# A change to a kernel

A Trainium2 kernel in raw Bass. Each change is traced through the code before it is run; then its result is given, and at the end why.

## The inputs

From the reference program:

~~~python
kernel_name = 'mk_decoder_postln_d1_seqx_r8_44c269'
~~~

The reference program's inputs, by name, type and shape:

~~~text
x: float32 [32, 64, 256]
ctx_512: float32 [32, 64, 64]
L0_attn_Wq: float32 [192, 256]
L0_attn_Wk: float32 [192, 256]
L0_attn_Wv: float32 [384, 256]
L0_attn_Wa: float32 [6, 256]
L0_attn_Wb: float32 [6, 256]
L0_attn_A_log: float32 [6]
L0_attn_dt_bias: float32 [6]
L0_attn_conv_q_w: float32 [192, 1, 4]
L0_attn_conv_k_w: float32 [192, 1, 4]
L0_attn_conv_v_w: float32 [384, 1, 4]
L0_attn_Wg: float32 [384, 256]
L0_attn_norm_w: float32 [64]
L0_attn_Wo: float32 [256, 384]
L0_xattn_q_norm_w: float32 [256]
L0_xattn_k_norm_w: float32 [64]
L0_xattn_w_out: float32 [256, 256]
L0_ffn_wa: float32 [256, 16]
L0_ffn_rg: float32 [16, 256, 128]
L0_ffn_rgb: float32 [16, 128]
L0_ffn_rw1: float32 [16, 256, 128]
L0_ffn_rb1: float32 [16, 128]
L0_ffn_rw2: float32 [16, 128, 256]
L0_ffn_rb2: float32 [16, 256]
L0_ffn_sg: float32 [2, 256, 128]
L0_ffn_sgb: float32 [2, 128]
L0_ffn_sw1: float32 [2, 256, 128]
L0_ffn_sb1: float32 [2, 128]
L0_ffn_sw2: float32 [2, 128, 256]
L0_ffn_sb2: float32 [2, 256]
~~~

## The kernel

This version passes the check below. Parts that the changes do not touch are left out, as marked.

~~~python
from contextlib import ExitStack
import numpy as np
import concourse.bass as bass
from concourse import mybir
F32 = mybir.dt.float32
BF16 = mybir.dt.bfloat16
U32 = mybir.dt.uint32
ALU = mybir.AluOpType
ACT = mybir.ActivationFunctionType
AXX = mybir.AxisListType.X
B, T, D = 32, 64, 256
NTOK = B * T
P = 128
NT = NTOK // P
KD = D // P
H, DK, DV = 6, 32, 64
HH = H // 2
KR = HH * DK
HV = H * DV
KSZ = 4
GT = 512
NG = NTOK // GT
SPG = GT // P
# ... lines 24 to 28 left out
NGATE = HV + 2 * H
NH, NKV, HD = 16, 4, 16
# ... lines 31 to 36 stand in the diff
C_ID = 0
# ... lines 38 to 44 left out
C_VM = C_KM + 8
# ... lines 46 to 52 stand in the diff
    f = np.arange(P)[None, :]
    t = np.arange(T)[None, :]
# ... lines 55 to 64 left out
    inv = (1.0 / np.float32(10000.0) ** (np.arange(0, HD, 2, dtype=np.float32) / np.float32(HD))).astype(np.float32)
    fr = np.outer(np.arange(T, dtype=np.float32), inv)
    emb = np.concatenate([fr, fr], -1)
    sign = np.where(np.arange(HD) < HD // 2, -1.0, 1.0)
# ... lines 69 to 74 stand in the diff
R_QN = R_DT + H
R_KN = R_QN + D
NROW = R_KN + CKV
W_TAP = 0
W_NORM = W_TAP + NCH * KSZ
W_GB = W_NORM + 1
W_B1 = W_GB + NE
NCOL = W_B1 + NE
def at(count):
    return count + HEAD
def alone(eng):
    eng.nop(nofuse=True)
def over(ap, axis, n):
    ap = ap.unsqueeze(axis)
# ... lines 89 to 95 stand in the diff
        engine_sems = {"pe": [], "act": [], "dve": [], "pool": []}
        def counted(engine, name):
            s = ctx.enter_context(nc.semaphore(name))
            engine_sems[engine].append(s)
            return s
        def dma_sem(name):
            return ctx.enter_context(nc.semaphore(name))
        def start_counts(eng, name):
            for s in engine_sems[name]:
# ... lines 105 to 127 stand in the diff
        small = sb("small", 8 * NT * H)
        work = sb("work", 12 * 1024)
        ident = consts[:, C_ID:C_ID + P]
        tmask = consts[:, C_TM:C_TM + T]
        ps = ctx.enter_context(nc.psum_tensor("ps", [P, 8, 512], F32))
        x3 = xn[:].rearrange("p (n d) -> p n d", d=D)
        xT3 = xT[:].rearrange("p (k n) -> p k n", k=KD)
        wc3 = wc[:].rearrange("p (k c) -> p k c", k=KD)
# ... lines 136 to 142 left out
        T_G, T_C, T_NK, T_RQ, T_A, T_B = range(6)
# ... lines 144 to 155 stand in the diff
        s_out = [dma_sem(f"out_done{u}") for u in range(2)]
        s_unit_in = [dma_sem(f"unit_in{u}") for u in range(2)]
        s_idb = counted("dve", "bf16_masks_ready")
# ... lines 159 to 244 left out
        s_w0 = counted("pe", "block_solves_ready")
# ... lines 246 to 251 left out
        s_og = counted("dve", "gated_ready")
# ... lines 253 to 263 left out
        s_rsd = counted("dve", "layernorm_scale_ready")
# ... lines 265 to 318 left out
        s_x2c = counted("dve", "second_layernorm_rows_kept")
        s_bn2 = counted("dve", "second_layernorm_stats_step")
        s_rqa = counted("act", "query_scale_act_step")
        s_rqd = counted("dve", "query_scale_ready")
# ... lines 323 to 351 stand in the diff
        s_lg = counted("pe", "router_logits_ready")
        s_el = counted("act", "router_exponentials_ready")
        s_rt = counted("dve", "routing_step")
# ... lines 355 to 358 left out
        s_acc0 = counted("dve", "outputs_started")
        s_h = counted("pe", "hidden_ready")
        s_ge = counted("act", "gate_branch_ready")
        s_yy = counted("dve", "hidden_product_ready")
        s_eo = counted("pe", "expert_output_ready")
        s_eot = counted("pe", "expert_output_tile_ready")
        s_ac = counted("dve", "expert_output_added")
        s_bn3 = counted("dve", "last_layernorm_stats_step")
# ... lines 367 to 377 stand in the diff
            sp.dma_start(consts[:], consts_d).then_inc(s_cst, 16)
            sp.dma_start(colp[:], col_d).then_inc(s_cst, 16)
# ... lines 380 to 386 stand in the diff
            sp.dma_start(wo3, wo_d.rearrange("(k p) c -> p k c", k=3)).then_inc(s_wo, 16)
# ... lines 388 to 394 stand in the diff
                    sp.wait_ge(s_rs, at(n + 1))
# ... lines 396 to 430 left out
            with sp.Fori(0, NT // 2) as i:
                for u in range(2):
# ... lines 433 to 435 left out
                    for z in range(2):
# ... lines 437 to 451 stand in the diff
                    sp.wait_ge(s_ob, at(n + 1))
# ... lines 453 to 464 stand in the diff
                pe.wait_ge(s_xs, at(g + 1))
                alone(pe)
                for m in range(SPG):
                    pe.wait_ge(s_gev, at(SPG * g + m - 1))
# ... lines 469 to 505 left out
                for m in range(SPG):
                    mm = pe.transpose(ps[:, 6, m * P:(m + 1) * P], ssb[:, m * P:(m + 1) * P], ident)
                mm.then_inc(s_sst, 1)
# ... lines 509 to 515 stand in the diff
                    n = 2 * i + u
# ... lines 517 to 519 left out
                    pe.matmul(ps[:, u, 0:H * T], consts[:, C_LTRI:C_LTRI + P],
# ... lines 521 to 603 left out
            with pe.Fori(0, NT // 2) as i:
# ... lines 605 to 653 left out
                for u in range(2):
                    n = 2 * i + u
                    pe.wait_ge(s_ove, at(n + 1))
                    alone(pe)
# ... lines 658 to 664 stand in the diff
                    pe.wait_ge(s_x2, at(n + 1))
# ... lines 666 to 671 left out
                for u in range(2):
# ... lines 673 to 676 left out
                    for k in range(KD):
# ... lines 678 to 683 stand in the diff
                    pe.wait_ge(s_cs, at(n + 1))
                    pe.wait_ge(s_cte, at(n - 1))
                    alone(pe)
                    pe.transpose(ps[0:NE, u, 0:P], combs[:, u, :], ident).then_inc(s_ct, 1)
                for u in range(2):
                    n = 2 * i + u
                    pe.wait_ge(s_cte, at(n + 1))
                    pe.wait_ge(s_acc0, at(n - 1))
# ... lines 692 to 726 stand in the diff
            act.wait_ge(s_cst, 48)
            with act.Fori(0, NG) as g:
# ... lines 729 to 813 left out
            with act.Fori(0, NT // 2) as i:
# ... lines 815 to 827 left out
                for u in range(2):
                    n = 2 * i + u
                    for f in range(2):
                        act.wait_ge(s_pt, at(2 * n + f + 1))
                        act.wait_ge(s_pv, at(n - 1))
                        act.activation(probT[:, u, f, :], ps[:, 6 + f, :], ACT.Copy).then_inc(s_pte, 1)
                for u in range(2):
# ... lines 835 to 837 left out
                    act.activation(oT[:, u].rearrange("p f n -> p (f n)"), ps[:, u, 0:D], ACT.Copy).then_inc(s_ove, 1)
            act.wait_ge(s_mv2, at(NT))
            act.activation(sd2, mv2[:, :, 1], ACT.Sqrt, bias=eps).then_inc(s_ln2a, 1)
            with act.Fori(0, NT // 2) as i:
                for u in range(2):
# ... lines 843 to 846 left out
                    act.activation(x2Ts[:, u], src, ACT.Copy)
                    act.activation(x2T3[:, :, bass.ds(n * P, P)], src, ACT.Copy).then_inc(s_x2e, 1)
                for u in range(2):
                    n = 2 * i + u
# ... lines 851 to 871 stand in the diff
                    act.wait_ge(s_bn3, at(2 * n + 2))
                    act.wait_ge(s_ri3, at(n - 1))
                    act.activation(sd3[:, u, :], mv3[:, u, 1:2], ACT.Sqrt, bias=eps).then_inc(s_sd3, 1)
        @block.vector
# ... lines 876 to 883 stand in the diff
                    r = ROWS[j]
# ... lines 885 to 924 left out
            with dve.Fori(0, NT // 2) as i:
                for u in range(2):
                    n = 2 * i + u
                    dve.wait_ge(s_kmm, at(n - 1))
                    for f in range(2):
                        ins = dve.tensor_tensor(blk[0:KR, u, f, 1], over(arena[0:KR, bass.ds(n * P + f * NTOK, P)], 1, HH),
# ... lines 931 to 933 left out
                    dve.tensor_tensor(est[:, u], est[:, u], over(small[:, bass.ds(n * H + T_C * NT * H, H)], 2, T),
                                      ALU.mult).then_inc(s_ec, 1)
# ... lines 936 to 940 left out
                    dve.tensor_tensor(rst[:, u].rearrange("p (f h) t -> p f (h t)", f=2), prod[:, :, 0], e2,
# ... lines 942 to 948 stand in the diff
            dve.wait_ge(s_kd, at(1))
            dve.tensor_reduce(rk, ksq.rearrange("p (n c) -> p n c", c=CKV), AXX, ALU.add).then_inc(s_kd, 1)
# ... lines 951 to 953 left out
            dve.tensor_tensor(ctx3, ctx3, over(rk, 2, CKV), ALU.mult).then_inc(s_kd, 1)
            dve.wait_ge(s_blk_in, 16 * 12)
# ... lines 956 to 962 stand in the diff
                    dve.wait_ge(s_z, at(n + 1))
                    dve.tensor_tensor(wsol[:, u, :], wsol[:, u, :], ps[:, 4 + u, 0:HV], ALU.subtract).then_inc(s_w2, 1)
                for u in range(2):
# ... lines 966 to 969 left out
                    dve.tensor_tensor(og[:, u, :], ps[:, 6 + u, 0:HV], sgr[:, u, :], ALU.mult).then_inc(s_og, 1)
                for u in range(2):
# ... lines 972 to 974 left out
                    dve.tensor_reduce(ms[:, u, :], osq[:, u, :].rearrange("p (h t) -> p h t", h=H), AXX,
                                      ALU.add).then_inc(s_ms, 1)
# ... lines 977 to 1005 left out
            with dve.Fori(0, NT // 2) as i:
# ... lines 1007 to 1026 left out
                for u in range(2):
# ... lines 1028 to 1030 left out
                    row = xn[:, bass.ds(n * D, D)]
# ... lines 1032 to 1044 left out
            with dve.Fori(0, NT // 2) as i:
                for u in range(2):
                    n = 2 * i + u
                    row = xn[:, bass.ds(n * D, D)]
                    dve.wait_ge(s_x2t, at(n - 1))
                    dve.wait_ge(s_x2c, at(n - 1))
                    dve.tensor_scalar(x2s[:, u, :], row, mv2_flat[:, bass.ds(2 * n, 1)], sd2[:, bass.ds(n, 1)],
                                      ALU.subtract, ALU.mult).then_inc(s_x2, 1)
                    dve.wait_ge(s_x2, at(n + 1))
                    alone(dve)
                    dve.tensor_copy(row, x2s[:, u, :]).then_inc(s_x2c, 1)
            steps = [0]
            def routed(ins):
                ins.then_inc(s_rt, 1)
                steps[0] += 1
                dve.wait_ge(s_rt, at(steps[0]))
# ... lines 1061 to 1065 left out
            for k, sel in enumerate((pick, pick2)):
                routed(dve.tensor_reduce(best[:, k], left, AXX, ALU.max))
                routed(dve.tensor_tensor(lower, left, over(best[:, k], 2, E), ALU.is_lt))
                routed(dve.scalar_tensor_tensor(lower, lower, 64.0, iota, ALU.mult, ALU.add))
                routed(dve.tensor_reduce(best[:, 2], lower, AXX, ALU.min))
                routed(dve.tensor_tensor(sel, iota, over(best[:, 2], 2, E), ALU.is_equal))
# ... lines 1072 to 1117 stand in the diff
                    row = xn[:, bass.ds(n * D, D)]
                    dve.wait_ge(s_ob, at(n - 1))
                    alone(dve)
                    dve.bn_stats(bn3[:, u, :], row).then_inc(s_bn3, 1)
                    dve.wait_ge(s_bn3, at(2 * n + 1))
                    alone(dve)
                    dve.bn_aggr(mv3[:, u, :], bn3[:, u, :]).then_inc(s_bn3, 1)
                for u in range(2):
                    n = 2 * i + u
                    row = xn[:, bass.ds(n * D, D)]
                    dve.wait_ge(s_sd3, at(n + 1))
                    dve.reciprocal(ri3[:, u, :], sd3[:, u, :]).then_inc(s_ri3, 1)
                    dve.wait_ge(s_ri3, at(n + 1))
                    dve.wait_ge(s_out[u], 16 * i + 16)
                    dve.tensor_scalar(ob[:, u, :], row, mv3[:, u, 0:1], ri3[:, u, :],
                                      ALU.subtract, ALU.mult).then_inc(s_ob, 1)
        @block.gpsimd
        def _(pool):
# ... lines 1136 to 1151 left out
            with pool.Fori(0, NT // 2) as i:
                for u in range(2):
# ... lines 1154 to 1158 left out
                    for f in range(2):
                        ins = pool.tensor_tensor(blk[0:KR, u, f, 0],
# ... lines 1161 to 1207 left out
            with pool.Fori(0, NT // 2) as i:
                for u in range(2):
# ... lines 1210 to 1215 left out
                    row = xn[:, bass.ds(n * D, D)]
                    pool.tensor_tensor(qt1[:, u, :], row, rope_q[0], ALU.mult)
                    for z in range(2):
                        ins = pool.tensor_tensor(qt2[:, u, :].rearrange(halves, h=NH, z=2)[:, :, z],
# ... lines 1220 to 1223 left out
                    pool.tensor_tensor(qr[:, u, :], qt1[:, u, :], qt2[:, u, :], ALU.add).then_inc(s_qr, 1)
                    pool.wait_ge(s_vin[u], 32 * (i + 1))
                    pool.wait_ge(s_pv, at(n - 1))
                    for s in range(2):
                        ins = pool.tensor_tensor(vblk[:, u, s].rearrange("p g (z c) -> p g z c", z=2),
# ... lines 1229 to 1232 left out
                for u in range(2):
# ... lines 1234 to 1236 left out
                    for f in range(2):
# ... lines 1238 to 1249 stand in the diff
    from concourse.bass_utils import run_bass_kernel_spmd as _run
    a = {k: _np.asarray(v) for k, v in inputs.items()}
    x = _np.ascontiguousarray(a["x"]).reshape(NTOK, D)
    wq, wk, wv = a["L0_attn_Wq"], a["L0_attn_Wk"], a["L0_attn_Wv"]
    cat = _np.concatenate
# ... lines 1255 to 1259 left out
    col[:, W_GB:W_GB + NE] = cat([a["L0_ffn_rgb"], a["L0_ffn_sgb"]]).T
    col[:, W_B1:W_B1 + NE] = cat([a["L0_ffn_rb1"], a["L0_ffn_sb1"]]).T
    row = cat([a["L0_attn_A_log"], a["L0_attn_dt_bias"], a["L0_xattn_q_norm_w"], a["L0_xattn_k_norm_w"]])
# ... lines 1263 to 1275 stand in the diff
    for name in arrays:
        arrays[name] = _np.ascontiguousarray(arrays[name], dtype=_np.float32)
        args.append(nc.dram_tensor(name + "_dram", arrays[name].shape, F32, kind="ExternalInput").ap())
    out = nc.dram_tensor("out_dram", (NTOK, D), F32, kind="ExternalOutput").ap()
# ... lines 1280 to 1282 left out
~~~

## The check

Each version is built for the chip and then run in the instruction-level simulator with its race detector on. The run must end, and the outputs must be finite and agree with the reference within bounds. A version can fail by a data race, a semaphore race, a deadlock, NaN or inf, wrong values, a read of memory that it has not written, or a refusal by the build. The simulator fills memory that was never written with NaN and refuses most reads of bytes that still belong to an earlier tile. The race detector takes semaphore waits and drains, with what follows from them, as order. Queue order serves between TensorE's matmuls and transposes, except in the row-tile case below; on another engine it does not order a compute instruction's write after an earlier compute instruction's read, whatever the distance. It also counts as data races, when nothing orders them, two engines on one PSUM bank and 32-partition quadrant, reads included; two matmuls from different row tiles of one tiling mode into one bank and quadrant; and two Pool instructions in which different Q7 cores both read or both write the same 16 partitions, the cores being counted from each operand's start partition. A wait on an engine's compute instruction covers its earlier compute instructions. Most reads of SBUF or PSUM bytes last written under another tensor's name are refused, padding included.

## Change 1, to the kernel above

~~~diff
--- before.py
+++ after.py
@@ -31,6 +31,8 @@
 CKV = NKV * HD
 E, SH, F = 16, 2, 128
 NE = E + SH
+NSLOT = 48
+EW = 2 * KD * F + D
 BL = 32
 HEAD = 16
 NEG = -1e30
@@ -46,7 +48,11 @@
 C_COS = C_VM + 32
 C_SIN = C_COS + HD
 C_IOTA = C_SIN + HD
-NCONST = C_IOTA + NE
+C_K128 = C_IOTA + NE
+C_TILE = C_K128 + NT
+C_PRE = C_TILE + NSLOT
+C_ONE = C_PRE + P
+NCONST = C_ONE + P
 def constants():
     c = np.zeros((P, NCONST), np.float32)
     p = np.arange(P)[:, None]
@@ -69,6 +75,10 @@
     c[:, C_COS:C_COS + HD] = np.tile(np.cos(emb), (2, 1))
     c[:, C_SIN:C_SIN + HD] = np.tile(np.sin(emb) * sign, (2, 1))
     c[:, C_IOTA:C_IOTA + NE] = np.arange(NE)[None, :]
+    c[:, C_K128:C_K128 + NT] = P * np.arange(NT)[None, :]
+    c[:, C_TILE:C_TILE + NSLOT] = np.arange(NSLOT)[None, :]
+    c[:, C_PRE:C_PRE + P] = p < f
+    c[:, C_ONE:C_ONE + P] = 1.0
     return c
 R_ALOG = 0
 R_DT = R_ALOG + H
@@ -89,7 +99,7 @@
     shape = list(ap.shape)
     shape[axis] = n
     return ap.to_broadcast(shape)
-def build(nc, xt_d, x_d, ctx_d, consts_d, row_d, col_d, wc_d, wg_d, wo_d, wout_d, wa_d, wexp_d, b2_d, out_d):
+def build(nc, xt_d, x_d, ctx_d, consts_d, row_d, col_d, wc_d, wg_d, wo_d, wout_d, wa_d, wexp_d, b2_d, bias_d, out_d):
     with ExitStack() as ctx:
         def sb(name, cols, dt=F32):
             return ctx.enter_context(nc.sbuf_tensor(name, [P, cols], dt))
@@ -105,23 +115,33 @@
                 eng.sem_inc(s, HEAD)
         scores_dr = nc.dram_tensor("scores_dr", [NT, P, H * T], F32, kind="Internal").ap()
         attend_dr = nc.dram_tensor("attend_dr", [NT, P, H * T], F32, kind="Internal").ap()
+        bias_dr = nc.dram_tensor("bias_dr", [3, E * 2 * F], BF16, kind="Internal").ap()
+        slots_dr = nc.dram_tensor("slots_dr", [(NSLOT + 4) * P, D], F32, kind="Internal").ap()
+        expert_dr = nc.dram_tensor("expert_dr", [NSLOT * P, D], F32, kind="Internal").ap()
         inverse_dr = nc.dram_tensor("inverse_dr", [2, 2, B, HH * BL * BL], F32, kind="Internal").ap()
+        BPC = E * 2 * F // P
         consts = sb("consts", NCONST)
         rowp = sb("rowp", NROW)
         colp = sb("colp", NCOL)
         idb = sb("idb", P, BF16)
+        onesb = sb("onesb", P, BF16)
         negb = sb("negb", 2 * T, BF16)
         xT = sb("xT", KD * NTOK)
         xn = sb("xn", NT * D)
         arena = sb("arena", 4 * NTOK)
-        vt = sb("vt", NT * HV)
-        sg = sb("sg", NT * HV)
+        vsg = sb("vsg", 2 * NT * HV)
+        vt = vsg[:, 0:NT * HV]
+        sg = vsg[:, NT * HV:2 * NT * HV]
         ab = sb("ab", NT * 2 * H)
         wc = sb("wc", KD * NCHAN)
         wg = sb("wg", KD * NGATE)
         wo = sb("wo", 3 * D)
         wout = sb("wout", KD * D)
         ctxn = sb("ctxn", NT * CKV)
+        zero = sb("zero", D)
+        brow = sb("brow", E * 2 * F, BF16)
+        bsp = sb("bsp", 3 * BPC)
+        bsb = sb("bsb", 3 * BPC, BF16)
         krope = sb("krope", NT * CKV)
         ropes = sb("ropes", 2 * D + 2 * CKV)
         n2 = sb("n2", NT * 2 * H)
@@ -144,12 +164,10 @@
         stats = small[:, 6 * NT * H:7 * NT * H]
         rq_tab = small[:, 7 * NT * H:7 * NT * H + NT]
         s_cst = dma_sem("constants_in")
-        s_wc = dma_sem("conv_weights_in")
-        s_wg = dma_sem("gate_weights_in")
+        s_wg = dma_sem("projection_weights_in")
         s_wo = dma_sem("out_weights_in")
         s_xt = [dma_sem(f"xt_in{g}") for g in range(NG)]
-        s_xn = dma_sem("x_in")
-        s_ctx = dma_sem("context_in")
+        s_xn = dma_sem("x_and_context_in")
         s_sc_out = [dma_sem(f"scores_out{u}") for u in range(2)]
         s_blk_in = dma_sem("blocks_in")
         s_inv_out = dma_sem("inverse_out")
@@ -323,29 +341,69 @@
         s_ln2a = counted("act", "second_layernorm_deviation_ready")
         s_ln2d = counted("dve", "second_layernorm_scale_ready")
         x2T3 = xT3
-        wbuf = vt[:, 0:2 * 768].rearrange("p (u c) -> p u c", u=2)
-        hbuf = vt[:, 1536:1536 + 2 * GT].rearrange("p (u c) -> p u c", u=2)
-        ybf = vt[:, 2560:2560 + 2 * GT].rearrange("p (u c) -> p u c", u=2)
-        x2s = vt[:, 3584:3584 + 2 * D].rearrange("p (u c) -> p u c", u=2)
-        x2Ts = vt[:, 4096:4096 + 2 * D].rearrange("p (u k n) -> p u k n", u=2, k=KD)
+        wres = vsg
+        wsh = work[:, 7768:7768 + SH * EW].rearrange("p (u c) -> p u c", u=SH)
+        hbuf = arena[:, 0:2 * GT].rearrange("p (u c) -> p u c", u=2)
+        ybf = arena[:, 1024:1024 + 2 * GT].rearrange("p (u c) -> p u c", u=2)
+        x2s = arena[:, 2048:2048 + 2 * D].rearrange("p (u c) -> p u c", u=2)
+        x2Ts = arena[:, 2560:2560 + 2 * D].rearrange("p (u k n) -> p u k n", u=2, k=KD)
         wab = sb("wab", KD * E)
         b2s = sb("b2s", D)
         def route(k):
-            return sg[:, k * NT * E:(k + 1) * NT * E].rearrange("p (n e) -> p n e", e=E)
-        elog, aff, lower, pick, pick2, spare = (route(k) for k in range(6))
-        elog_flat = sg[:, 0:NT * E]
-        comb_flat = sg[:, 2048:2048 + NT * NE]
-        best = sg[:, 6 * NT * E:6 * NT * E + 8 * NT].rearrange("p (k n) -> p k n", k=8)
-        comb = sg[:, 2048:2048 + NT * NE].rearrange("p (n e) -> p n e", e=NE)
-        combs = sg[:, 2400:2400 + 2 * NE].rearrange("p (u e) -> p u e", u=2)
-        combT = sg[:, 2448:2448 + 2 * P].rearrange("p (u n) -> p u n", u=2)
-        ob = sg[:, 2816:2816 + 2 * D].rearrange("p (u c) -> p u c", u=2)
-        bn3 = sg[:, 3328:3340].rearrange("p (u c) -> p u c", u=2)
-        mv3 = sg[:, 3340:3344].rearrange("p (u c) -> p u c", u=2)
-        sd3 = sg[:, 3344:3346].rearrange("p (u c) -> p u c", u=2)
-        ri3 = sg[:, 3346:3348].rearrange("p (u c) -> p u c", u=2)
+            return arena[:, 3072 + k * NT * E:3072 + (k + 1) * NT * E].rearrange("p (n e) -> p n e", e=E)
+        elog, aff, lower, pick, pick2, spare, chosen, cum, cum2, slot = (route(k) for k in range(10))
+        elog_flat = arena[:, 3072:3072 + NT * E]
+        best = arena[:, 5632:5632 + 8 * NT].rearrange("p (k n) -> p k n", k=8)
+        w_flat = arena[:, 5632 + 5 * NT:5632 + 7 * NT]
+        byexp = arena[:, 5760:5760 + 8 * E].rearrange("p (k e) -> p k e", k=8)
+        comb_flat = arena[:, 5888:5888 + NT * NE]
+        comb = comb_flat.rearrange("p (n e) -> p n e", e=NE)
+        combs = arena[:, 6176:6176 + 2 * NE].rearrange("p (u e) -> p u e", u=2)
+        combT = arena[:, 6212:6212 + 2 * P].rearrange("p (u n) -> p u n", u=2)
+        by_tile = arena[:, 6468:6468 + NSLOT * E].rearrange("p (j e) -> p j e", e=E)
+        expert_f = arena[:, 7236:7236 + NSLOT]
+        bn3 = arena[:, 7284:7296].rearrange("p (u c) -> p u c", u=2)
+        mv3 = arena[:, 7296:7300].rearrange("p (u c) -> p u c", u=2)
+        sd3 = arena[:, 7300:7302].rearrange("p (u c) -> p u c", u=2)
+        ri3 = arena[:, 7302:7304].rearrange("p (u c) -> p u c", u=2)
+        ob = arena[:, 7304:7304 + 2 * D].rearrange("p (u c) -> p u c", u=2)
+        slots_i = sb("slots_i", 2 * NT, U32)
+        idxs = sb("idxs", 2 * 8, U32)
+        expert_i = sb("expert_i", NSLOT, U32)
+        W4 = 4
+        xg = work[:, 0:W4 * D].rearrange("p (v c) -> p v c", v=W4)
+        xgT = work[:, 1024:1024 + W4 * D].rearrange("p (v k n) -> p v k n", v=W4, k=KD)
+        geb = work[:, 2048:2048 + W4 * F].rearrange("p (v c) -> p v c", v=W4)
+        yhb = work[:, 2560:2560 + W4 * F].rearrange("p (v c) -> p v c", v=W4)
+        yTb = work[:, 3072:3072 + W4 * F].rearrange("p (v c) -> p v c", v=W4)
+        yob = work[:, 3584:3584 + W4 * D].rearrange("p (v c) -> p v c", v=W4)
+        xst = work[:, 9304:9304 + 2 * 4 * D].rearrange("p (b c) -> p b c", b=2)
+        got = vsg[:, 0:2 * 8 * D].rearrange("p (b k c) -> p b k c", b=2, k=8)
+        s_zero_in = dma_sem("slots_cleared")
+        s_brow = dma_sem("biases_in_then_parts_out_then_rows_in")
+        s_wr = dma_sem("routed_weights_in")
+        s_scat = [dma_sem(f"rows_scattered{b}") for b in range(2)]
+        s_xg = [dma_sem(f"slot_rows_in{v}") for v in range(W4)]
+        s_yout = [dma_sem(f"slot_rows_out{v}") for v in range(W4)]
+        s_got = [dma_sem(f"expert_rows_in{b}") for b in range(2)]
+        s_bs = counted("dve", "bias_parts_ready")
+        s_mask = counted("dve", "chosen_experts_ready")
+        s_pre = counted("pe", "prefix_counts_ready")
+        s_comb = counted("dve", "combine_weights_ready")
+        s_slots = counted("dve", "slots_ready")
+        s_xst = counted("act", "rows_staged")
+        s_ix = counted("pool", "slot_numbers_staged")
+        s_xgt = counted("pe", "slot_rows_turned")
+        s_xge = counted("act", "slot_rows_turned_in_sbuf")
+        s_hh = counted("pe", "slot_hidden_ready")
+        s_gg = counted("act", "slot_gate_ready")
+        s_yh = counted("dve", "slot_product_ready")
+        s_yt = counted("pe", "slot_product_turned")
+        s_yte = counted("dve", "slot_product_turned_in_sbuf")
+        s_yo = counted("pe", "slot_output_ready")
+        s_yoe = counted("act", "slot_output_in_sbuf")
+        s_f1 = counted("dve", "expert_rows_added")
         s_rw = dma_sem("router_weights_in")
-        s_we = [dma_sem(f"expert_weights_in{u}") for u in range(2)]
         s_x2 = counted("dve", "second_layernorm_done")
         s_x2t = counted("pe", "tokens_turned")
         s_x2e = counted("act", "tokens_turned_in_sbuf")
@@ -367,11 +425,12 @@
         s_sd3 = counted("act", "last_layernorm_deviation_ready")
         s_ri3 = counted("dve", "last_layernorm_scale_ready")
         s_ob = counted("dve", "output_rows_ready")
-        ROUTE_STEPS = 21
         UIN = 1 + 2 + 8
         block = ctx.enter_context(nc.Block())
         @block.sync
         def _(sp):
+            for v in range(W4):
+                sp.sem_inc(s_yout[v], 16)
             for u in range(2):
                 sp.sem_inc(s_out[u], 16)
                 sp.sem_inc(s_sc_out[u], 16)
@@ -380,7 +439,7 @@
             sp.dma_start(rowp[:], row_d.partition_broadcast(P)).then_inc(s_cst, 16)
             sp.dma_start(xT3[:, :, 0:GT], xt_d.rearrange("(k p) n -> p k n", k=KD)[:, :, 0:GT]).then_inc(s_xt[0], 16)
             sp.dma_start(wg3, wg_d.rearrange("(k p) c -> p k c", k=KD)).then_inc(s_wg, 16)
-            sp.dma_start(wc3, wc_d.rearrange("(k p) c -> p k c", k=KD)).then_inc(s_wc, 16)
+            sp.dma_start(wc3, wc_d.rearrange("(k p) c -> p k c", k=KD)).then_inc(s_wg, 16)
             for g in range(1, NG):
                 sp.dma_start(xT3[:, :, g * GT:(g + 1) * GT],
                              xt_d.rearrange("(k p) n -> p k n", k=KD)[:, :, g * GT:(g + 1) * GT]).then_inc(s_xt[g], 16)
@@ -388,7 +447,15 @@
             sp.dma_start(wout3, wout_d.rearrange("(k p) c -> p k c", k=KD)).then_inc(s_wo, 16)
             sp.dma_start(x3, x_d.rearrange("(n p) d -> p n d", p=P)).then_inc(s_xn, 16)
             sp.dma_start(ctxn[:].rearrange("p (n c) -> p n c", c=CKV),
-                         ctx_d.rearrange("(n p) c -> p n c", p=P)).then_inc(s_ctx, 16)
+                         ctx_d.rearrange("(n p) c -> p n c", p=P)).then_inc(s_xn, 16)
+            sp.dma_start(bsp[:, 0:BPC], bias_d).then_inc(s_brow, 16)
+            sp.wait_ge(s_bs, at(1))
+            for j in range(NSLOT + 4):
+                sp.dma_start(slots_dr[j * P:(j + 1) * P], zero[:]).then_inc(s_zero_in, 16)
+            sp.wait_ge(s_bs, at(6))
+            sp.dma_start(bias_dr.rearrange("k (p c) -> p k c", p=P), bsb[:].rearrange("p (k c) -> p k c", k=3)).then_inc(s_brow, 16)
+            sp.wait_ge(s_brow, 32)
+            sp.dma_start(brow[0:3, :], bias_dr).then_inc(s_brow, 16)
             with sp.Fori(0, NT // 2) as i:
                 for u in range(2):
                     n = 2 * i + u
@@ -437,15 +504,28 @@
                         sp.dma_start(vdup[64 * z:64 * z + 64, u],
                                      ctx_d.rearrange("(n s k) c -> n k s c", s=2, k=T)[bass.ds(n, 1)]
                                      .rearrange("n k s c -> (n k) s c")).then_inc(s_vin[u], 16)
-            sp.wait_ge(s_w0, at(NT))
+            sp.wait_ge(s_og, at(NT))
+            sp.wait_ge(s_rsd, at(NT))
+            for e in range(0, E, 4):
+                sp.dma_start(wres[:, e * EW:(e + 4) * EW].rearrange("p (e c) -> p e c", e=4),
+                             wexp_d[e:e + 4].rearrange("e p c -> p e c")).then_inc(s_wr, 16)
+            sp.dma_start(wsh, wexp_d[E:NE].rearrange("e p c -> p e c")).then_inc(s_rw, 16)
             sp.dma_start(wab[:].rearrange("p (k e) -> p k e", k=KD),
                          wa_d.rearrange("(k p) e -> p k e", k=KD)).then_inc(s_rw, 16)
             sp.dma_start(b2s[0:NE, :], b2_d).then_inc(s_rw, 16)
-            with sp.Fori(0, NE // 2) as i:
-                for u in range(2):
-                    e = 2 * i + u
-                    sp.wait_ge(s_eo, at(4 * (e - 1)))
-                    sp.dma_start(wbuf[:, u, :], wexp_d[bass.ds(e, 1)].rearrange("e p c -> p (e c)")).then_inc(s_we[u], 16)
+            for b in range(2):
+                sp.wait_ge(s_scat[b], 16 * NT)
+            for v in range(W4):
+                sp.dma_start(xg[:, v, :], slots_dr[v * P:(v + 1) * P]).then_inc(s_xg[v], 16)
+            with sp.Fori(0, NSLOT // W4) as i:
+                for v in range(W4):
+                    j = W4 * i + v
+                    sp.wait_ge(s_xgt, at(j + 1))
+                    sp.dma_start(xg[:, v, :], slots_dr[bass.ds((j + W4) * P, P)]).then_inc(s_xg[v], 16)
+                for v in range(W4):
+                    j = W4 * i + v
+                    sp.wait_ge(s_yoe, at(j + 1))
+                    sp.dma_start(expert_dr[bass.ds(j * P, P)], yob[:, v, :]).then_inc(s_yout[v], 16)
             with sp.Fori(0, NT // 2) as i:
                 for u in range(2):
                     n = 2 * i + u
@@ -453,12 +533,13 @@
                     sp.dma_start(out_d[bass.ds(n * P, P)], ob[:, u, :]).then_inc(s_out[u], 16)
             for u in range(2):
                 sp.wait_ge(s_out[u], 16 * (NT // 2) + 16)
+            for v in range(W4):
+                sp.wait_ge(s_xg[v], 16 * (NSLOT // W4 + 1))
         @block.tensor
         def _(pe):
             start_counts(pe, "pe")
             pe.wait_ge(s_cst, 48)
-            pe.wait_ge(s_wg, 16)
-            pe.wait_ge(s_wc, 16)
+            pe.wait_ge(s_wg, 32)
             for g in range(NG):
                 pe.wait_ge(s_xt[g], 16)
             with pe.Fori(0, NG) as g:
@@ -509,7 +590,7 @@
             pe.wait_ge(s_n2, at(NG))
             pe.wait_ge(s_gev, at(NT))
             pe.wait_ge(s_conv, at(NCH * NG))
-            pe.wait_ge(s_idb, at(2))
+            pe.wait_ge(s_idb, at(3))
             alone(pe)
             with pe.Fori(0, NT // 2) as i:
                 for u in range(2):
@@ -658,7 +739,7 @@
                     for k in range(KD):
                         mm = pe.matmul(ps[:, u, D:2 * D], oT[:, u, k, :], wout3[:, k, :], start=(k == 0), stop=(k == KD - 1))
                     mm.then_inc(s_xp, 1)
-            pe.wait_ge(s_rw, 32)
+            pe.wait_ge(s_rw, 48)
             with pe.Fori(0, NT // 2) as i:
                 for u in range(2):
                     n = 2 * i + u
@@ -678,6 +759,11 @@
                         mm = pe.matmul(ps[:, 2 + u, 0:E], x2Ts[:, u, k, :], wab[:, k * E:(k + 1) * E],
                                        start=(k == 0), stop=(k == KD - 1))
                     mm.then_inc(s_lg, 1)
+            pe.wait_ge(s_mask, at(1))
+            pe.matmul(ps[:, 6, 0:NT * E], consts[:, C_PRE:C_PRE + P], chosen.rearrange("p n e -> p (n e)"),
+                      start=True, stop=True)
+            pe.matmul(ps[:, 7, 0:NT * E], consts[:, C_ONE:C_ONE + P], chosen.rearrange("p n e -> p (n e)"),
+                      start=True, stop=True).then_inc(s_pre, 1)
             with pe.Fori(0, NT // 2) as i:
                 for u in range(2):
                     n = 2 * i + u
@@ -692,35 +778,71 @@
                     alone(pe)
                     pe.matmul(ps[:, 2 + u, 0:D], combT[0:NE, u, :], b2s[0:NE, :], start=True, stop=True).then_inc(s_b2, 1)
             pe.wait_ge(s_acc0, at(NT))
-            alone(pe)
-            with pe.Fori(0, NE // 2) as i:
-                for k in range(2 * NG + 1):
-                    if k < 2 * NG:
-                        u, g = divmod(k, NG)
-                        m = 2 * NG * i + k
-                        if g == 0:
-                            pe.wait_ge(s_we[u], 16 * (i + 1))
-                        pe.wait_ge(s_yy, at(m - 1))
-                        alone(pe)
+            def shared_expert(u):
+                for g in range(NG + 1):
+                    m = NG * u + g
+                    if g < NG:
+                        if m >= 2:
+                            pe.wait_ge(s_yy, at(m - 1))
                         for w in range(2):
                             for c in range(KD):
                                 o = w * KD * F + c * F
-                                mm = pe.matmul(ps[:, 2 * w + k % 2, :], wbuf[:, u, o:o + F], x2T3[:, c, g * GT:(g + 1) * GT],
+                                mm = pe.matmul(ps[:, 2 * w + g % 2, :], wsh[:, u, o:o + F], x2T3[:, c, g * GT:(g + 1) * GT],
                                                start=(c == 0), stop=(c == KD - 1))
                         mm.then_inc(s_h, 1)
-                    if k > 0:
-                        u, g = divmod(k - 1, NG)
-                        m = 2 * NG * i + k - 1
+                    if g > 0:
+                        m = NG * u + g - 1
                         pe.wait_ge(s_yy, at(m + 1))
-                        alone(pe)
                         for t in range(SPG):
-                            pe.wait_ge(s_ac, at(SPG * (m - 1) + t + 1))
-                            alone(pe)
-                            mm = pe.matmul(ps[:, 4 + t, 0:D], ybf[:, (k - 1) % 2, t * P:(t + 1) * P],
-                                           wbuf[:, u, 2 * KD * F:2 * KD * F + D], start=True, stop=True)
+                            if m > 0:
+                                pe.wait_ge(s_ac, at(SPG * (m - 1) + t + 1))
+                            mm = pe.matmul(ps[:, 4 + t, 0:D], ybf[:, (g - 1) % 2, t * P:(t + 1) * P],
+                                           wsh[:, u, 2 * KD * F:EW], start=True, stop=True)
                             if t < SPG - 1:
                                 mm.then_inc(s_eot, 1)
                         mm.then_inc(s_eo, 1)
+            shared_expert(0)
+            pe.wait_ge(s_ac, at(NT))
+            pe.wait_ge(s_yy, at(NG))
+            pe.wait_ge(s_wr, 64)
+            pe.wait_ge(s_brow, 48)
+            pe.wait_ge(s_slots, at(1))
+            with pe.Fori(0, NSLOT // W4) as i:
+                for v in range(W4):
+                    j = W4 * i + v
+                    pe.wait_ge(s_xg[v], 16 * (i + 1))
+                    pe.wait_ge(s_yte, at(j - W4 + 1))
+                    alone(pe)
+                    for k in range(KD):
+                        mm = pe.transpose(ps[:, 2 * v, k * P:(k + 1) * P], xg[:, v, k * P:(k + 1) * P], ident)
+                    mm.then_inc(s_xgt, 1)
+                which = []
+                for v in range(W4):
+                    j = W4 * i + v
+                    e = pe.value_load(expert_i[0:1, bass.ds(j, 1)], min_val=0, max_val=E - 1)
+                    which.append(e)
+                    pe.wait_ge(s_xge, at(j + 1))
+                    pe.wait_ge(s_yoe, at(j - W4 + 1))
+                    alone(pe)
+                    h = ps[:, 2 * v + 1, 0:2 * F]
+                    pe.matmul(h, onesb[0:3, :], brow[0:3, bass.ds(e * (2 * F), 2 * F)], start=True, stop=False)
+                    for k in range(KD):
+                        mm = pe.matmul(h, xgT[:, v, k, :],
+                                       wres[:, bass.ds(e * EW + k * 2 * F, 2 * F)], start=False, stop=(k == KD - 1))
+                    mm.then_inc(s_hh, 1)
+                for v in range(W4):
+                    j = W4 * i + v
+                    pe.wait_ge(s_yh, at(j + 1))
+                    alone(pe)
+                    pe.transpose(ps[:, 2 * v, 2 * P:3 * P], yhb[:, v, :], ident).then_inc(s_yt, 1)
+                for v in range(W4):
+                    j = W4 * i + v
+                    pe.wait_ge(s_yte, at(j + 1))
+                    alone(pe)
+                    pe.matmul(ps[:, 2 * v + 1, D:2 * D], yTb[:, v, :], wres[:, bass.ds(which[v] * EW + 2 * KD * F, D)],
+                              start=True, stop=True).then_inc(s_yo, 1)
+            pe.wait_ge(s_yoe, at(NSLOT))
+            shared_expert(1)
         @block.scalar
         def _(act):
             start_counts(act, "act")
@@ -851,21 +973,44 @@
                     act.wait_ge(s_lg, at(n + 1))
                     alone(act)
                     act.activation(elog_flat[:, bass.ds(n * E, E)], ps[:, 2 + u, 0:E], ACT.Exp, scale=-1.0).then_inc(s_el, 1)
+            act.wait_ge(s_x2c, at(NT))
+            with act.Fori(0, NT // 8) as i:
+                for b in range(2):
+                    act.wait_ge(s_scat[b], 128 * i + 16)
+                    alone(act)
+                    act.activation(xst[:, b, :], xn[:, bass.ds((2 * i + b) * 4 * D, 4 * D)], ACT.Copy).then_inc(s_xst, 1)
             with act.Fori(0, NT // 2) as i:
                 for u in range(2):
                     n = 2 * i + u
                     act.wait_ge(s_ct, at(n + 1))
                     act.wait_ge(s_b2, at(n - 1))
                     act.activation(combT[0:NE, u, :], ps[0:NE, u, 0:P], ACT.Copy).then_inc(s_cte, 1)
-            with act.Fori(0, NE // 2) as i:
-                for k in range(2 * NG):
-                    m = 2 * NG * i + k
-                    e = 2 * i + k // NG
+            def shared_expert(u):
+                for g in range(NG):
+                    m = NG * u + g
                     act.wait_ge(s_h, at(m + 1))
-                    act.wait_ge(s_yy, at(m - 1))
-                    alone(act)
-                    act.activation(hbuf[:, k % 2, :], ps[:, k % 2, :], ACT.Gelu,
-                                   bias=colp[:, bass.ds(e + W_GB, 1)]).then_inc(s_ge, 1)
+                    if m >= 2:
+                        act.wait_ge(s_yy, at(m - 1))
+                    act.activation(hbuf[:, g % 2, :], ps[:, g % 2, :], ACT.Gelu,
+                                   bias=colp[:, E + u + W_GB:E + u + W_GB + 1]).then_inc(s_ge, 1)
+            shared_expert(0)
+            with act.Fori(0, NSLOT // W4) as i:
+                for v in range(W4):
+                    j = W4 * i + v
+                    act.wait_ge(s_xgt, at(j + 1))
+                    act.wait_ge(s_hh, at(j - W4 + 1))
+                    act.activation(xgT[:, v].rearrange("p k n -> p (k n)"), ps[:, 2 * v, 0:D], ACT.Copy).then_inc(s_xge, 1)
+                for v in range(W4):
+                    j = W4 * i + v
+                    act.wait_ge(s_hh, at(j + 1))
+                    act.wait_ge(s_yh, at(j - W4 + 1))
+                    act.activation(geb[:, v, :], ps[:, 2 * v + 1, 0:F], ACT.Gelu).then_inc(s_gg, 1)
+                for v in range(W4):
+                    j = W4 * i + v
+                    act.wait_ge(s_yo, at(j + 1))
+                    act.wait_ge(s_yout[v], 16 * i + 16)
+                    act.activation(yob[:, v, :], ps[:, 2 * v + 1, D:2 * D], ACT.Copy).then_inc(s_yoe, 1)
+            shared_expert(1)
             with act.Fori(0, NT // 2) as i:
                 for u in range(2):
                     n = 2 * i + u
@@ -876,8 +1021,18 @@
         def _(dve):
             start_counts(dve, "dve")
             dve.wait_ge(s_cst, 48)
+            dve.memset(zero[:], 0.0).then_inc(s_bs, 1)
+            dve.memset(onesb[:], 1.0).then_inc(s_idb, 1)
             dve.tensor_copy(idb[:], ident).then_inc(s_idb, 1)
             dve.tensor_copy(negb[:], consts[:, C_NEG:C_NEG + 2 * T]).then_inc(s_idb, 1)
+            dve.wait_ge(s_brow, 16)
+            for k in range(3):
+                if k > 0:
+                    dve.wait_ge(s_bs, at(2 * k))
+                    dve.tensor_tensor(bsp[:, k * BPC:(k + 1) * BPC], bsp[:, (k - 1) * BPC:k * BPC],
+                                      bsb[:, (k - 1) * BPC:k * BPC], ALU.subtract).then_inc(s_bs, 1)
+                    dve.wait_ge(s_bs, at(2 * k + 1))
+                dve.tensor_copy(bsb[:, k * BPC:(k + 1) * BPC], bsp[:, k * BPC:(k + 1) * BPC]).then_inc(s_bs, 1)
             with dve.Fori(0, NG) as g:
                 for j in range(NCH):
                     m = NCH * g + j
@@ -942,7 +1097,7 @@
                                       ALU.mult).then_inc(s_rs, 1)
                     dve.tensor_tensor(ast[:, u].rearrange("p (f h) t -> p f (h t)", f=2), prod[:, :, 1], e2,
                                       ALU.mult).then_inc(s_as, 1)
-            dve.wait_ge(s_ctx, 16)
+            dve.wait_ge(s_xn, 32)
             dve.memset(eps, 1e-5).then_inc(s_zero, 1)
             dve.memset(eps16, HD * 1e-5).then_inc(s_zero, 1)
             dve.tensor_tensor(ksq, ctxn[:], ctxn[:], ALU.mult).then_inc(s_kd, 1)
@@ -956,7 +1111,7 @@
             invert(dve, s_invd, 0, 2, tmp_d)
             dve.wait_ge(s_as, at(NT))
             dve.memset(ps[:, 4:6, :], 0.0).then_inc(s_zero, 1)
-            dve.wait_ge(s_xn, 16)
+            dve.wait_ge(s_xn, 32)
             with dve.Fori(0, NT // 2) as i:
                 for u in range(2):
                     n = 2 * i + u
@@ -1072,46 +1227,99 @@
                 if k == 0:
                     routed(dve.scalar_tensor_tensor(spare, sel, -4.0, left, ALU.mult, ALU.add))
                     left = spare
+            dve.tensor_tensor(chosen, pick, pick2, ALU.add).then_inc(s_mask, 1)
+            dve.wait_ge(s_pre, at(1))
+            routed(dve.tensor_copy(slot, ps[:, 6, 0:NT * E].rearrange("p (n e) -> p n e", e=E)))
+            routed(dve.tensor_copy(cum, ps[:, 7, 0:NT * E].rearrange("p (n e) -> p n e", e=E)))
+            routed(dve.tensor_tensor(slot, slot, cum, ALU.subtract))
+            def running_sum(a, b, n):
+                d = 1
+                while d < n:
+                    dve.tensor_copy(b[:, 0:d], a[:, 0:d])
+                    routed(dve.tensor_tensor(b[:, d:n], a[:, d:n], a[:, 0:n - d], ALU.add))
+                    a, b, d = b, a, 2 * d
+                return a
+            upto = running_sum(cum, cum2, NT)
+            routed(dve.tensor_tensor(slot, slot, upto, ALU.add))
+            routed(dve.tensor_tensor(spare, over(upto[:, NT - 1], 2, NT), over(consts[:, C_K128:C_K128 + NT], 1, E), ALU.is_gt))
+            routed(dve.tensor_reduce(byexp[:, 0], spare, AXX, ALU.add))
+            routed(dve.tensor_copy(byexp[:, 1], byexp[:, 0]))
+            last = running_sum(byexp[:, 1], byexp[:, 2], E)
+            routed(dve.tensor_tensor(byexp[:, 3], last, byexp[:, 0], ALU.subtract))
+            routed(dve.tensor_scalar(byexp[:, 3], byexp[:, 3], float(P), None, ALU.mult))
+            routed(dve.tensor_tensor(slot, slot, over(byexp[:, 3], 1, NT), ALU.add))
+            for k, sel in enumerate((pick, pick2)):
+                routed(dve.tensor_tensor(lower, sel, slot, ALU.mult))
+                routed(dve.tensor_reduce(best[:, 3 + k], lower, AXX, ALU.add))
+                routed(dve.tensor_copy(slots_i[:].rearrange("p (n k) -> p n k", k=2)[:, :, k], best[:, 3 + k]))
+            routed(dve.tensor_tensor(by_tile, over(last, 1, NSLOT), over(consts[:, C_TILE:C_TILE + NSLOT], 2, E), ALU.is_le))
+            routed(dve.tensor_reduce(expert_f, by_tile, AXX, ALU.add))
+            routed(dve.tensor_scalar(expert_f, expert_f, float(E - 1), None, ALU.min))
+            dve.tensor_copy(expert_i[:], expert_f).then_inc(s_slots, 1)
             routed(dve.tensor_tensor(best[:, 3], best[:, 0], best[:, 1], ALU.add))
             routed(dve.reciprocal(best[:, 4], best[:, 3]))
             for k, sel in enumerate((pick, pick2)):
                 routed(dve.tensor_tensor(best[:, 5 + k], best[:, k], best[:, 4], ALU.mult))
                 routed(dve.tensor_tensor(sel, sel, over(best[:, 5 + k], 2, E), ALU.mult))
-            routed(dve.memset(comb, 1.0))
-            routed(dve.tensor_tensor(comb[:, :, 0:E], pick, pick2, ALU.add))
+            dve.wait_ge(s_mask, at(1))
+            dve.tensor_tensor(comb[:, :, 0:E], pick, pick2, ALU.add).then_inc(s_comb, 1)
+            dve.memset(comb[:, :, E:NE], 1.0).then_inc(s_comb, 1)
             dve.wait_ge(s_x2c, at(NT))
             with dve.Fori(0, NT // 2) as i:
                 for u in range(2):
                     n = 2 * i + u
                     row = xn[:, bass.ds(n * D, D)]
                     dve.wait_ge(s_b2, at(n + 1))
+                    dve.wait_ge(s_xst, at(NT // 4))
                     dve.scalar_tensor_tensor(row, row, 2.0, ps[:, 2 + u, 0:D], ALU.mult, ALU.add).then_inc(s_acc0, 1)
-            with dve.Fori(0, NE // 2) as i:
-                def add_outputs(k):
-                    g = k % NG
-                    m = 2 * NG * i + k
-                    e = 2 * i + k // NG
-                    for t in range(SPG):
-                        n = SPG * g + t
-                        if t < SPG - 1:
-                            dve.wait_ge(s_eot, at(3 * m + t + 1))
-                        else:
-                            dve.wait_ge(s_eo, at(m + 1))
-                        dve.wait_ge(s_ac, at(2 * NG * SPG * i + k * SPG + t - NG * SPG + 1))
-                        row = xn[:, n * D:(n + 1) * D]
-                        dve.scalar_tensor_tensor(row, ps[:, 4 + t, 0:D], comb_flat[:, bass.ds(e + n * NE, 1)], row,
-                                                 ALU.mult, ALU.add).then_inc(s_ac, 1)
-                for k in range(2 * NG + 1):
-                    if k < 2 * NG:
-                        m = 2 * NG * i + k
-                        e = 2 * i + k // NG
+            def shared_expert(u):
+                for g in range(NG + 1):
+                    if g < NG:
+                        m = NG * u + g
                         dve.wait_ge(s_ge, at(m + 1))
-                        dve.wait_ge(s_eo, at(m - 1))
-                        dve.scalar_tensor_tensor(ybf[:, k % 2, :], ps[:, 2 + k % 2, :], colp[:, bass.ds(e + W_B1, 1)],
-                                                 hbuf[:, k % 2, :], ALU.add, ALU.mult).then_inc(s_yy, 1)
-                    if k > 0:
-                        add_outputs(k - 1)
-            dve.wait_ge(s_ac, at(NE * NT))
+                        if m >= 2:
+                            dve.wait_ge(s_eo, at(m - 1))
+                        dve.scalar_tensor_tensor(ybf[:, g % 2, :], ps[:, 2 + g % 2, :], colp[:, E + u + W_B1:E + u + W_B1 + 1],
+                                                 hbuf[:, g % 2, :], ALU.add, ALU.mult).then_inc(s_yy, 1)
+                    if g > 0:
+                        m = NG * u + g - 1
+                        for t in range(SPG):
+                            n = SPG * (g - 1) + t
+                            if t < SPG - 1:
+                                dve.wait_ge(s_eot, at(3 * m + t + 1))
+                            else:
+                                dve.wait_ge(s_eo, at(m + 1))
+                            if u > 0:
+                                dve.wait_ge(s_ac, at(n + 1))
+                            row = xn[:, n * D:(n + 1) * D]
+                            dve.tensor_tensor(row, ps[:, 4 + t, 0:D], row, ALU.add).then_inc(s_ac, 1)
+            dve.wait_ge(s_acc0, at(NT))
+            shared_expert(0)
+            with dve.Fori(0, NSLOT // W4) as i:
+                for v in range(W4):
+                    j = W4 * i + v
+                    dve.wait_ge(s_gg, at(j + 1))
+                    dve.wait_ge(s_yt, at(j - W4 + 1))
+                    dve.tensor_tensor(yhb[:, v, :], ps[:, 2 * v + 1, F:2 * F], geb[:, v, :], ALU.mult).then_inc(s_yh, 1)
+                for v in range(W4):
+                    j = W4 * i + v
+                    dve.wait_ge(s_yt, at(j + 1))
+                    dve.wait_ge(s_yo, at(j - W4 + 1))
+                    dve.tensor_copy(yTb[:, v, :], ps[:, 2 * v, 2 * P:3 * P]).then_inc(s_yte, 1)
+            shared_expert(1)
+            dve.wait_ge(s_ac, at(2 * NT))
+            with dve.Fori(0, NT // 8) as i:
+                for b in range(2):
+                    dve.wait_ge(s_got[b], 128 * (i + 1))
+                    for t in range(4):
+                        n = 8 * i + 4 * b + t
+                        row = xn[:, bass.ds(n * D, D)]
+                        for k in range(2):
+                            if k > 0:
+                                dve.wait_ge(s_f1, at(2 * n + 1))
+                            dve.scalar_tensor_tensor(row, got[:, b, 2 * t + k, :], w_flat[:, bass.ds(n + k * NT, 1)], row,
+                                                     ALU.mult, ALU.add).then_inc(s_f1, 1)
+            dve.wait_ge(s_f1, at(2 * NT))
             with dve.Fori(0, NT // 2) as i:
                 for u in range(2):
                     n = 2 * i + u
@@ -1238,12 +1446,40 @@
                         ins = pool.tensor_tensor(kblk[:, u, f], over(kqT[:, u, 0, f, :], 1, 8),
                                                  over(consts[:, C_KM:C_KM + 8], 2, P), ALU.mult)
                     ins.then_inc(s_kb, 1)
-            pool.wait_ge(s_rt, at(ROUTE_STEPS))
+            pool.wait_ge(s_slots, at(1))
+            pool.wait_ge(s_zero_in, 16 * (NSLOT + 4))
+            with pool.Fori(0, NT // 8) as i:
+                for b in range(2):
+                    pool.wait_ge(s_scat[b], 128 * i)
+                    pool.tensor_copy(idxs[:, 8 * b:8 * b + 8], slots_i[:, bass.ds((2 * i + b) * 8, 8)]).then_inc(s_ix, 1)
+                    pool.wait_ge(s_xst, at(2 * i + b + 1))
+                    pool.wait_ge(s_ix, at(2 * i + b + 1))
+                    alone(pool)
+                    for c in range(8):
+                        pool.indirect_dma_start(
+                            out=slots_dr, out_offset=bass.IndirectOffsetOnAxis(ap=idxs[:, 8 * b + c:8 * b + c + 1], axis=0),
+                            in_=xst[:, b, c // 2 * D:(c // 2 + 1) * D], in_offset=None).then_inc(s_scat[b], 16)
+            pool.wait_ge(s_comb, at(2))
             with pool.Fori(0, NT // 2) as i:
                 for u in range(2):
                     n = 2 * i + u
                     pool.wait_ge(s_ct, at(n - 1))
                     pool.tensor_copy(combs[:, u, :], comb_flat[:, bass.ds(n * NE, NE)]).then_inc(s_cs, 1)
+            for v in range(W4):
+                pool.wait_ge(s_yout[v], 16 * (NSLOT // W4) + 16)
+            pool.wait_ge(s_yo, at(NSLOT))
+            with pool.Fori(0, NT // 8) as i:
+                for b in range(2):
+                    m = NT // 4 + 2 * i + b
+                    pool.wait_ge(s_f1, at(8 * (2 * i + b - 2) + 8))
+                    pool.tensor_copy(idxs[:, 8 * b:8 * b + 8], slots_i[:, bass.ds((2 * i + b) * 8, 8)]).then_inc(s_ix, 1)
+                    pool.wait_ge(s_ix, at(m + 1))
+                    alone(pool)
+                    for c in range(8):
+                        pool.indirect_dma_start(
+                            out=got[:, b, c, :], out_offset=None, in_=expert_dr,
+                            in_offset=bass.IndirectOffsetOnAxis(ap=idxs[:, 8 * b + c:8 * b + c + 1], axis=0)
+                        ).then_inc(s_got[b], 16)
 def kernel(**inputs):
     import numpy as _np
     import concourse.bacc as _bacc
@@ -1263,13 +1499,16 @@
     g = cat([a["L0_ffn_rg"], a["L0_ffn_sg"]])
     w1 = cat([a["L0_ffn_rw1"], a["L0_ffn_sw1"]])
     w2 = cat([a["L0_ffn_rw2"], a["L0_ffn_sw2"]])
-    lay = lambda w: w.reshape(NE, KD, P, F).transpose(0, 2, 1, 3).reshape(NE, P, KD * F)
+    lay = lambda w: w.reshape(-1, KD, P, F).transpose(0, 2, 1, 3).reshape(-1, P, KD * F)
+    pair = lambda u, w: cat([u.reshape(-1, KD, P, F), w.reshape(-1, KD, P, F)], axis=3).transpose(0, 2, 1, 3).reshape(-1, P, 2 * KD * F)
     arrays = {
         "xt": x.T, "x": x, "ctx": a["ctx_512"].reshape(NTOK, CKV), "consts": constants(),
         "row": row.reshape(NROW), "col": col,
         "wc": cat([wq, wk, wv]).T, "wg": cat([a["L0_attn_Wg"], a["L0_attn_Wa"], a["L0_attn_Wb"]]).T,
         "wo": a["L0_attn_Wo"].T, "wout": a["L0_xattn_w_out"].T, "wa": a["L0_ffn_wa"],
-        "wexp": cat([lay(g), lay(w1), w2], axis=2), "b2": cat([a["L0_ffn_rb2"], a["L0_ffn_sb2"]]),
+        "wexp": cat([cat([pair(g[0:E], w1[0:E]), w2[0:E]], axis=2), cat([lay(g[E:NE]), lay(w1[E:NE]), w2[E:NE]], axis=2)]),
+        "b2": cat([a["L0_ffn_rb2"], a["L0_ffn_sb2"]]),
+        "bias": cat([a["L0_ffn_rgb"], a["L0_ffn_rb1"]], axis=1).reshape(P, E * 2 * F // P),
     }
     nc = _bacc.Bacc("TRN2", target_bir_lowering=False, num_devices=1)
     args = []
~~~

### Trace

1. The diff, in order.
   - Constants: `NSLOT = 48`, `EW = 768`, and four tables behind `C_IOTA`.
   - `build` gains `bias_d`; three DRAM scratch tensors; `onesb`, `zero`, `brow`, `bsp`, `bsb`; `vt` and `sg` become halves of `vsg`.
   - `s_wc` folds into `s_wg`, `s_ctx` into `s_xn`.
   - Views: `wres` on `vsg`, `wsh`, `xst` and the four-deep slot buffers on `work`, routing tables on `arena`; new semaphores.
   - SP: bias round trip, clearing of slots, expert weights, slot loads and stores, `s_yout` pre-raised by 16.
   - PE: prefix matmuls in banks 6 and 7, shared experts, slot loop over all eight banks.
   - ACT: staging into `xst`, shared experts, slot loop.
   - DVE: bias parts, slot arithmetic, shared experts, final addition.
   - Pool: scatter, then gather.
   - Host: `pair` layout and `bias`.

2. Sizes. `vsg` has 2 * 16 * 384 = 12288 columns; `wres` needs 16 * 768 = 12288, an exact fit. `wsh` is `work` 7768 to 9304; `xst` is 9304 to 11352, inside 12288. The last `arena` view ends at 7304 + 512 = 7816, inside 8192. In `arena`, `by_tile` ends at 6468 + 768 = 7236, where `expert_f` starts. All views are in bounds.

3. Merged loads. `s_wg` gets two increments of 16 and PE waits for 32, the full sum. `s_xn` gets two, and both printed waits ask 32. `s_rw` gets `wsh`, `wab` and `b2s`, 48, and PE asks 48. `s_wr` gets four, 64 asked. The Trainium skill, on DMA, says only the full count shows that data landed, and these are full counts.

4. Bias chain. DVE raises `s_bs`: `zero` makes 1, the copy for k=0 makes 2, the subtraction for k=1 makes 3, its copy 4, then 5 and 6. The waits `at(2)`, `at(3)`, `at(4)`, `at(5)` follow exactly. SP waits `at(6)` before the store of `bsb`, and `at(1)` before `zero` is read. `s_brow` goes 16, 32, 48: the second DMA is issued only after DVE passed 16, the third after SP passed 32. No two of its DMAs overlap, so no mixed count. `s_idb` has three increments here against PE's `at(3)`.

5. Prefix matmuls. `s_mask` comes after `chosen`; PE waits for it and writes banks 6 and 7; DVE waits `s_pre` before reading them. Two matmuls on the same row tile are in queue order.

6. Scatter, the Pool side. For i=0, b=0:
   - `pool.wait_ge(s_scat[b], 128 * i)` asks 0, already met.
   - The copy to `idxs` raises `s_ix`.
   - `pool.wait_ge(s_xst, at(2 * i + b + 1))` asks 31, that is 30 plus one staging.
   - Then eight `indirect_dma_start` raise `s_scat[0]` by 16 each, to 128.
   For i=1 the wait asks 128, the full sum of the first trip. The total is NT // 8 = 2 trips * 128 = 256, and SP asks `16 * NT` = 256. Pool and SP thus both count from zero.

7. Scatter, the ACT side. `act.wait_ge(s_scat[b], 128 * i + 16)` asks 16 at i=0, before the only instruction that raises `s_xst`: `act.activation(xst[:, b, :], ... ).then_inc(s_xst, 1)`. Question: does anything give `s_scat[0]` its first 16? `s_scat` is declared in this change, so any raise of it must be in an added line. The added raises at the head of SP are `for v in range(W4): sp.sem_inc(s_yout[v], 16)`; the following loop over u shows `s_out` and `s_sc_out`. `start_counts` raises only `engine_sems`, and `s_scat` comes from `dma_sem`, which appends nothing there. The only increments are the Pool DMAs of step 6.

8. The cycle. ACT at i=0, b=0 needs `s_scat[0]` >= 16. Pool's DMAs that would supply it stand behind `s_xst` >= 31. `s_xst` is at 30 and rises only after ACT's wait. Neither moves. The offset of 16 is right for a semaphore pre-raised by 16, as with `s_yout` and its `16 * i + 16`; here the Pool and SP counts of 0 and 256 show a start at zero.

9. What else stops. ACT never reaches `combT`, so `s_cte` stays at 30 and PE halts before its bias matmul, which needs `s_cte` `at(1)`. DVE halts at `s_b2`. SP halts at `s_scat[b]` >= 256. No timing lets any engine past.

10. Remaining places, briefly. The slot loop's buffer reuse: `xg` is refilled after `s_xgt` `at(j + 1)`; `yob` is rewritten after `s_yout[v]` at `16 * i + 16`, with its 16 present. The gather into `got` overlies `wres` and waits for `s_yo` `at(NSLOT)`, the last routed weight read. `s_f1` `at(8 * (2 * i + b - 2) + 8)` asks 22 for the first, met by 30, and 30 for the second, met too. For m=2 it asks 38, the eight additions of the first half, as needed. These lie beyond the halt anyway.

11. Before the halt, the riskiest new access is the load of `wsh` over `work` and of `wres` over `vsg` after `s_og` and `s_rsd`. The earlier users of `work` are mostly in left-out lines; nothing printed shows a conflict.

12. Forecast. The cycle between `s_scat` and `s_xst` is certain on every schedule, at the first trip of the staging loop. Races earlier are only conceivable in unseen lines. The expected result is a hang, with ACT waiting for 16 on a semaphore that stays at 0.

Verdict before the run: it deadlocks (chance of passing: 3 in 100).

### Result

The version deadlocked.

~~~text
DeadlockException: Deadlock detected!
simulate(): machine quiescent with 5 timeline(s) still parked — deadlock:
  Core 0: PL waits for ACT, ACT waits for PL.
  The program has branches, so an instruction said to be still to come may never run.
  Core 0: PL is stuck at I-4192 (EventSemaphore, just before kernel.py:1459): rows_staged (Sem222) is 16 and must be >= 17. ACT I-2127 (Activation, kernel.py:981) would add 1, but comes 2 instructions after I-2116, where ACT is stuck; 1 more instruction would add to it.
  Core 0: ACT is stuck at I-2116 (EventSemaphore, just before kernel.py:981): rows_scattered0 (Sem205) is 0 and must be >= 16. PL I-4195 (DMACopy, kernel.py:1459) would add 16, but comes 2 instructions after I-4192, where PL is stuck; 7 more instructions would add to it.
  Core 0: PE is stuck at I-1173 (RegisterAlu, just before kernel.py:773): combine_weights_staged (Sem241) is 16 and must be >= 17. PL I-4269 (TensorCopy, kernel.py:1467) would add 1, but comes 43 instructions after I-4192, where PL is stuck; 1 more instruction would add to it.
  Core 0: DVE is stuck at I-3194 (EventSemaphore, just before kernel.py:1274): output_bias_ready (Sem244) is 16 and must be >= 17. PE I-1188 (Matmult, kernel.py:779) would add 1, but comes 8 instructions after I-1173, where PE is stuck; 1 more instruction would add to it.
  Core 0: SP is stuck at I-356 (EventSemaphore, just before kernel.py:519): rows_scattered0 (Sem205) is 0 and must be >= 256. PL I-4195 (DMACopy, kernel.py:1459) would add 16, but comes 2 instructions after I-4192, where PL is stuck; 7 more instructions would add to it.
~~~

## Trying a fix

Steps 7 and 8 found it: ACT needs `rows_scattered0` at 16 but holds 0, Pool needs `rows_staged` at 17 but holds 16 (step 6 says 31 and 30; `HEAD` is 16). The staging wait must count from zero, like Pool's `128 * i` and SP's 256.

~~~diff
--- before.py
+++ after.py
@@ -977,5 +977,5 @@
             with act.Fori(0, NT // 8) as i:
                 for b in range(2):
-                    act.wait_ge(s_scat[b], 128 * i + 16)
+                    act.wait_ge(s_scat[b], 128 * i)
                     alone(act)
                     act.activation(xst[:, b, :], xn[:, bass.ds((2 * i + b) * 4 * D, 4 * D)], ACT.Copy).then_inc(s_xst, 1)
~~~

The first staging of each buffer now asks 0, and the second asks 128, when all eight scatters from it have landed. Later scatters follow `s_xst`, so they cannot race with that wait. The totals stay 256 for SP. The risk is what the halt hid: the slot loop, the register-addressed weights, the gather, and left-out users of `work`. The printed counts there agree, so passing is more likely than not. Chance of passing: 77 in 100.

The patched version passed the check.

The run confirms that the staging wait was the fault and that nothing behind the halt fails this check. The one-line patch cures the fault. It gives up no part of the change and adds no order: the second trip waits for all eight scatters from its half of `xst`. The other printed waits on `s_scat` already count from zero.

## Why change 1 failed

Two unmet waits that each stand before the other's only possible increment never end; the rule follows from the code and was borne out by the run. Before the change there was no staging and no `s_scat`, so no such ring existed. A chip would hang as well: the Trainium skill on debugging hangs names an unsatisfiable set of semaphore waits as a cause. No chip run is shown.

The trace in hindsight. The forecast of a deadlock was right. Steps 7 and 8 decided it, with the correct cycle between `s_scat` and `s_xst`.

False points, the numbers because `HEAD = 16`:
- Step 6, "asks 31, that is 30 plus one staging": it asks 17, from 16. Step 8 repeats 31 and 30.
- Step 9, "`s_cte` stays at 30": it stays at 16.
- Step 10, "asks 22 for the first, met by 30, and 30 for the second": 8 and 16, met by 16; then "38" is 24. The trip called "m=2" is the one with `2 * i + b` = 2; the code's `m` is 6 there.

Step 9, "PE halts before its bias matmul, which needs `s_cte`": PE halts earlier, on `combine_weights_staged`, because Pool's `combs` copy lies behind the scatter.

Step 7 excluded a raise in left-out lines by the name being new; the printed value 0 bears that out. Step 11's doubt about `work` rested on left-out lines; the patched version passed.

To carry over. When a change makes two engines wait on each other, check that each wait, on its first trip too, can be met by increments that do not themselves stand behind it. An extra 16 in a first-trip wait needs a raise in advance or another such increment.
